# A change to a kernel

A Trainium2 kernel in raw Bass. Each change is traced through the code before it is run; then its result is given, and at the end why.

## The inputs

From the reference program:

~~~python
kernel_name = 'mk_xattn_ffn_d2_seqx_r8_d925c9'
~~~

The reference program's inputs, by name, type and shape:

~~~text
x: float32 [4, 512, 128]
ctx_1024: float32 [4, 77, 128]
L0_xattn_conv_w: float32 [4, 128, 128]
L0_xattn_conv_b: float32 [128]
L0_ffn_routing_W: float32 [8, 128]
L0_ffn_expert_bias: float32 [8]
L0_ffn_sW1: float32 [128, 64]
L0_ffn_sb1: float32 [64]
L0_ffn_sW2: float32 [64, 128]
L0_ffn_sb2: float32 [128]
L0_ffn_rW1: float32 [8, 128, 64]
L0_ffn_rb1: float32 [8, 64]
L0_ffn_rW2: float32 [8, 64, 128]
L0_ffn_rb2: float32 [8, 128]
L1_xattn_Wq: float32 [128, 128]
L1_xattn_bq: float32 [128]
L1_xattn_Wk: float32 [128, 128]
L1_xattn_bk: float32 [128]
L1_xattn_Wv: float32 [128, 128]
L1_xattn_bv: float32 [128]
L1_xattn_Wo: float32 [128, 128]
L1_xattn_bo: float32 [128]
L1_ffn_W_exp: float32 [128, 512]
L1_ffn_b_exp: float32 [512]
L1_ffn_up_weights: float32 [9, 256, 2, 2]
L1_ffn_up_bias: float32 [512]
L1_ffn_down_weights: float32 [9, 256, 2, 2]
L1_ffn_W_con: float32 [512, 128]
L1_ffn_b_con: float32 [128]
L1_ffn_down_bias: float32 [128]
~~~

## The kernel

This version passes the check below. Parts that the changes do not touch are left out, as marked.

~~~python
from contextlib import ExitStack
import concourse.bass as bass
from concourse import mybir
F32 = mybir.dt.float32
F32R = mybir.dt.float32r
BF16 = mybir.dt.bfloat16
ALU = mybir.AluOpType
ACT = mybir.ActivationFunctionType
AX = mybir.AxisListType
P = 128
EPS = 1e-5
def two_layer_block(nc, inp, out):
    x, ctx_in = inp["x"], inp["ctx_1024"]
    B, S, D = x.shape
    C = ctx_in.shape[1]
    NT = S // P
    RATE = inp["L0_xattn_conv_w"].shape[0]
    HALF = S // 2
    TC = (C - RATE) // RATE + 1
    E, HE = inp["L0_ffn_rb1"].shape
    NJ = E * HE // P
    HID = inp["L1_ffn_W_exp"].shape[1]
    NH = HID // P
    HEADS = 16
    HD = D // HEADS
    NG = D // 32
    HG = HEADS // NG
    SCALE = float(HD) ** -0.5
    NB = 3
    CUT1 = HALF - TC - P
    CUT3 = S - C - 3 * P
    CW = 96
    ctx = ExitStack()
    with ctx:
        def sb(name, shape, dt=F32):
            return ctx.enter_context(nc.sbuf_tensor(name, shape, dt))
        def sem(name):
            return ctx.enter_context(nc.semaphore(name))
        X = sb("X", [P, B, NT, D])
        XS = sb("XS", [P, B, NT, D])
# ... lines 41 to 64 left out
        phalf = sb("phalf", [P, NT, 2])
        ident = sb("ident", [P, P])
        identb = sb("identb", [P, P], BF16)
        rows = sb("rows", [32, P])
# ... lines 69 to 104 left out
        KR = sb("KR", [96, NG, B * C], F32R)
        hm = sb("hm", [96, HG])
        ones_p = sb("ones_p", [P, HG, C])
        KS = sb("KS", [P, NG, B, HG, C], F32R)
        VA = sb("VA", [C, B, HEADS, 32])
# ... lines 110 to 112 left out
        QS = sb("QS", [P, 2, NG, S], F32R)
        nm = sb("nm", [P, NT, HEADS])
        mx = sb("mx", [P, NT, NG, 32], F32R)
        mT = sb("mT", [P, 2, S], F32R)
        pe_ = sil[0:C, :, :]
        pring = 4
        US = sb("US", [P, 2, NG, S])
# ... lines 120 to 123 left out
        BW = sb("BW", [P, 3, 12, 2, 2])
        M = sb("M", [P, 2, 3, 8, 8])
# ... lines 126 to 128 left out
        MR = sb("MR", [P, 3, 2, NH, 8])
# ... lines 130 to 135 left out
        U = sb("U", [P, 2, NH, D + 2])
        V = sb("V", [P, 2, NH, D])
        wup = sb("wup", [P, HID])
        bup = sb("bup", [P, NH])
        ge = g
        bank = [ctx.enter_context(nc.psum_tensor(f"bank{i}", [P, S], F32)) for i in range(8)]
        bw_dram = nc.dram_tensor("bw_dram", (2, 4, 24, 32), F32, kind="Internal").ap()
        mid_dram = nc.dram_tensor("mid_dram", (8, P, 8), F32, kind="Internal").ap()
        mh_dram = nc.dram_tensor("mh_dram", (3, 2, HID, 8), F32, kind="Internal").ap()
        names = """ld_xc ld_conv ld_rows ld_w1 ld_w2 ld_bc ld_cx ld_wa ld_wk ld_wv ld_wexp ld_wcon bw_sorted ld_bw
        rows_z ident_ready consts_ready masks_ready cols_ps cols_ready pool_step dve_step act_step
        conv_ve conv_rstd conv_nrm conv_tp conv_T conv_ps s0_ve s0_ready x1_done
        ve_ready rstd_ready ln_nrm tp_ps nT_ready logits_ps lg_ready compared ln_ready sp_ready
        beats_ready a_ready cnat_z comb_ready combT_ps cT_ready combT_ready hid_ps silu_done gate_ps gated y_ps x2_done
        cxT_ps cxT_ready k_ps kf_ready k_split KR_ready KS_ready KS_ones v_ps VA_z VA_ready
        q_ps qf_ready q_split a_ps max_done mx_z mx_ready mT_ps mT_ready
        s_ps exp_done pv_done us_ready ut_ps an_ready anT_ps aT_ready o_ps bo_added x3_done
        ones_ready M_ready mid_stored M_sorted MR_ready G_ready wexpT_ps bf_ps bf_ready wup_ps wup_ready bup_ready
        hid1_ps gelu_done y1_ps bfin_sum bfin_added x4_done stored""".split()
        s = {n: sem(n) for n in names}
        ld_x = [sem("ld_x_first"), sem("ld_x_rest")]
        ld_xs = [sem("ld_xs_first"), sem("ld_xs_rest")]
        ld_Q = [[sem(f"ld_Q{u}{q}") for q in range(NG)] for u in range(2)]
        ld_M = [sem(f"ld_M{u}") for u in range(2)]
        block = ctx.enter_context(nc.Block())
        R_RB1, R_SB1, R_BQ, R_BK, R_BE, R_UB, R_RW = 0, 4, 5, 6, 7, 11, 15
        NR = R_RW + E
        UT_BANKS = (0, 1, 1, 0)
        UT_SLOTS = (9, 10, 12, 13)
        GATE_BANKS = (4, 5, 2, 3)
        BF_SLOTS = (9, 11, 14)
        def T_BANK(k):
            return 0 if k < 2 * B else 2 if k == 2 * B else 4 + k % 2
        @block.sync
        def _(sp_):
            dma = sp_.dma_start
            def load_shifted(b0, b1):
                bs = slice(b0, b1)
                for t in range(2):
                    dma(XS[:, bs, t, :], x[bs, TC + P * t:TC + P * t + P, :].rearrange("b p d -> p b d")).then_inc(ld_xs[b0 > 0], 16)
                dma(XS[:, bs, 2, :], x[bs, HALF + C:HALF + C + P, :].rearrange("b p d -> p b d")).then_inc(ld_xs[b0 > 0], 16)
                dma(XS[0:CUT3, bs, 3, :], x[bs, HALF + C + P:S, :].rearrange("b p d -> p b d")).then_inc(ld_xs[b0 > 0], 16)
                dma(XS[CUT3:P, bs, 3, :], ctx_in[bs, :, :].rearrange("b p d -> p b d")).then_inc(ld_xs[b0 > 0], 16)
            def load_stream(b0, b1):
                dma(X[:, b0:b1, :, :].rearrange("p b t d -> p (b t) d"),
                    x[b0:b1].rearrange("b (t p) d -> p (b t) d", p=P)).then_inc(ld_x[b0 > 0], 16)
            def row(name):
                return inp[name].rearrange("(a d) -> a d", a=1)
            for b in range(B):
                dma(xc[TC * b:TC * b + TC, :, :],
                    x[b, HALF:HALF + TC * RATE, :].rearrange("(j r) d -> j r d", r=RATE)).then_inc(s["ld_xc"], 16)
            load_shifted(0, 1)
            load_stream(0, 1)
            dma(convw[:, :, :], inp["L0_xattn_conv_w"].rearrange("r i o -> i r o")).then_inc(s["ld_conv"], 16)
# ... lines 190 to 210 left out
            W = [inp["L1_ffn_up_weights"], inp["L1_ffn_down_weights"]]
# ... lines 212 to 230 left out
            sp_.wait_ge(s["k_split"], 1)
            for gq in range(NG):
                r = slice(32 * gq, 32 * gq + 32)
                for at, src in ((0, kh), (32, kl), (64, kh)):
                    dma(KR[at:at + 32, gq, :].bitcast(F32), src[r, :].bitcast(F32)).then_inc(s["KR_ready"], 16)
            sp_.wait_ge(s["M_ready"], 1)
            dma(mid_dram.rearrange("i p j -> p i j"), Mo[:, 1, :, :]).then_inc(s["mid_stored"], 16)
# ... lines 238 to 243 left out
                mid_dram.rearrange("i (n c) j -> n i (c j)", c=8)).then_inc(s["M_sorted"], 16)
            sp_.wait_ge(s["M_sorted"], 16 * 4)
            for d in range(3):
                dma(MR[:, d, :, :, :].rearrange("p u t j -> p (u t) j"),
                    mh_dram[d].rearrange("u (t p) j -> p (u t) j", p=P)).then_inc(s["MR_ready"], 16)
            def stack_q(b, gq):
                u = b % 2
                sp_.wait_ge(s["q_split"], b + 1)
                if b >= 2:
                    sp_.wait_ge(s["exp_done"], HEADS * (b - 2) + HG * (gq + 1))
                r = slice(32 * gq, 32 * gq + 32)
                for at, src in ((0, qh), (32, qh), (64, ql)):
                    dma(QS[at:at + 32, u, gq, :].bitcast(F32), src[r, u, :].bitcast(F32)).then_inc(ld_Q[u][gq], 16)
            def stack_max(b):
                u = b % 2
                sp_.wait_ge(s["mT_ready"], b + 1)
                if b >= 2:
                    sp_.wait_ge(s["exp_done"], HEADS * (b - 1))
                for gq in range(NG):
                    dma(QS[96:128, u, gq, :].bitcast(F32), mT[32 * gq:32 * gq + 32, u, :].bitcast(F32)).then_inc(ld_M[u], 16)
            for gq in range(NG):
                stack_q(0, gq)
            for b in range(-1, B):
                if b + 2 < B:
                    stack_q(b + 2, 0)
                    stack_q(b + 2, 1)
                if b + 1 < B:
                    stack_max(b + 1)
                if b + 2 < B:
                    stack_q(b + 2, 2)
                    stack_q(b + 2, 3)
            for b in range(B):
                sp_.wait_ge(s["x4_done"], b + 1)
                dma(out[b].rearrange("(t p) d -> p t d", p=P), X[:, b, :, :]).then_inc(s["stored"], 16)
            sp_.wait_ge(s["stored"], 16 * B)
        @block.gpsimd
        def _(pool):
            gp = nc.gpsimd
            n = [0]
            def step(ins):
                n[0] += 1
                ins.then_inc(s["pool_step"], 1)
                pool.wait_ge(s["pool_step"], n[0])
            gp.memset(rows[:, :], 0.0).then_inc(s["rows_z"], 1)
            step(gp.memset(ident[:, :], 0.0))
            gp.affine_select(out=ident[:, :], in_=ident[:, :], compare_op=ALU.not_equal, fill=1.0, base=0,
                             pattern=[[-1, P]], channel_multiplier=1).then_inc(s["ident_ready"], 1)
            gp.memset(cpad[:, :, :, :], 0.0).then_inc(s["consts_ready"], 1)
            gp.memset(mhalf[:, :], -0.5)
            gp.memset(phalf[:, :], 0.5)
            gp.memset(raw[:, :], 0.0)
            step(gp.memset(keep[:, :], 1.0))
            gp.memset(keep[:, 1:2], 0.0)
            gp.memset(keep[:, 3:4], 0.0)
# ... lines 298 to 303 left out
            def shift_scales(b):
                u = b % 2
                pool.wait_ge(s["s0_ve"], b + 1)
                if b >= 2:
                    pool.wait_ge(s["x1_done"], b - 1)
                gp.tensor_tensor(smean[:, u, :], smv[:, u, :, 0], keep[:, :], ALU.mult)
                step(gp.tensor_tensor(srs[:, u, :], sve[:, u, :], mhalf[:, :], ALU.pow))
                step(gp.tensor_tensor(srs[:, u, :], srs[:, u, :], keep[:, :], ALU.mult))
                gp.tensor_tensor(srs[:, u, :], srs[:, u, :], raw[:, :], ALU.add).then_inc(s["s0_ready"], 1)
            def rstd_of(k):
                pool.wait_ge(s["ve_ready"], k + 1)
                gp.tensor_tensor(rstd[:, k % 2, :], ve[:, k % 2, :], mhalf[:, :], ALU.pow).then_inc(s["rstd_ready"], 1)
            def count_beaten(b):
                pool.wait_ge(s["compared"], b + 1)
                step(gp.tensor_tensor(ties[:, :, :, :].rearrange("p t e f -> p t (e f)"),
                                      ties[:, :, :, :].rearrange("p t e f -> p t (e f)"),
                                      tri[:, :, :].rearrange("p e f -> p (e f)").unsqueeze(1).broadcast_to((P, NT, E * E)), ALU.mult))
                gp.tensor_tensor(beats[:, :, :, :].rearrange("p t e f -> p (t e f)"),
                                 beats[:, :, :, :].rearrange("p t e f -> p (t e f)"),
                                 ties[:, :, :, :].rearrange("p t e f -> p (t e f)"), ALU.add).then_inc(s["beats_ready"], 1)
            def roots_of(b):
                pool.wait_ge(s["sp_ready"], b + 1)
                gp.tensor_tensor(roots[:, :, :], top[:, :, 0:2], phalf[:, :, :], ALU.pow).then_inc(s["a_ready"], 1)
# ... lines 327 to 338 left out
            def block_stage(m):
# ... lines 340 to 344 left out
                for d in range(3):
                    Mi = M[:, src, d, :, :].rearrange("p i (h c l) -> p i h c l", c=2, l=lo)
                    Wm = BW[:, d, m::3, :, :] if d == 1 else BW[:, d, 4 * m:4 * m + 4, :, :]
                    for r in range(2):
                        for c, t_ in ((0, pa), (1, pb)):
# ... lines 350 to 353 left out
                for d in range(3):
                    Mn = M[:, dst, d, :, :].rearrange("p i (h c l) -> p i h c l", c=2, l=lo)
                    for r in range(2):
                        a_ = pa[:, r, d, :].rearrange("p (i h l) -> p i h l", i=8, l=lo)
                        b_ = pb[:, r, d, :].rearrange("p (i h l) -> p i h l", i=8, l=lo)
                        last = gp.tensor_tensor(Mn[:, :, :, r, :], a_, b_, ALU.add)
                step(last)
            def blocks_out():
                step(gp.tensor_copy(Mo[0:64, :, :, :].rearrange("p d i j -> p (d i j)"), M[0:64, 1, :, :, :].rearrange("p d i j -> p (d i j)")))
                for d in range(3):
                    last = gp.tensor_copy(Mo[64:128, d, :, :], M[64:128, 1, d, :, :].rearrange("p i j -> p j i"))
                last.then_inc(s["M_ready"], 1)
                pool.wait_ge(s["M_ready"], 1)
            def head_keys(gqs):
                pool.wait_ge(s["KR_ready"], 16 * 3 * NG)
                pool.wait_ge(s["masks_ready"], 1)
                for gq in gqs:
                    for b in range(B):
                        gp.tensor_tensor(KS[0:96, gq, b, :, :],
                                         KR[:, gq, C * b:C * b + C].bitcast(F32).unsqueeze(1).broadcast_to((96, HG, C)),
                                         hm[:, :].unsqueeze(2).broadcast_to((96, HG, C)), ALU.mult).then_inc(s["KS_ready"], 1)
            def digit_matrix(u, d):
                for t in range(NH):
# ... lines 377 to 380 left out
                    elif d == 1:
                        for b6 in range(2):
                            last = gp.tensor_tensor(G1[:, u, t, 64 * b6:64 * b6 + 64].rearrange("p (j k) -> p j k", k=8),
                                                    MR[:, 1, u, t, :].unsqueeze(2).broadcast_to((P, 8, 8)),
                                                    mk1[:, b6, :].unsqueeze(1).broadcast_to((P, 8, 8)), ALU.mult)
                    else:
                        last = gp.tensor_tensor(G2[:, u, t, :, :].rearrange("p v (c k) -> p (v c) k", k=64),
                                                MR[:, 2, u, t, :].unsqueeze(2).broadcast_to((P, 8, 64)),
                                                mk2[:, :].unsqueeze(1).broadcast_to((P, 8, 64)), ALU.mult)
                last.then_inc(s["G_ready"], 1)
            def add_row(b, k, row_, done):
                pool.wait_ge(s["ln_nrm"], k)
                gp.tensor_tensor(X[:, b, :, :], X[:, b, :, :], row_[:, :].unsqueeze(1).broadcast_to((P, NT, D)),
                                 ALU.add).then_inc(s[done], 1)
# ... lines 395 to 444 left out
        def _(act_):
            sc = nc.scalar
            n = [0]
            def step(ins):
                n[0] += 1
                ins.then_inc(s["act_step"], 1)
                act_.wait_ge(s["act_step"], n[0])
            def copy_nT(k):
                act_.wait_ge(s["tp_ps"], k + 1)
                sc.copy(nT[:, k % 2, :], bank[T_BANK(k)][:, :]).then_inc(s["nT_ready"], 1)
            def copy_q(b):
                act_.wait_ge(s["q_ps"], b + 1)
                if b >= 1:
                    act_.wait_ge(s["q_split"], b)
                sc.activation(qf[:, :], bank[min(b, 1)][:, :], ACT.Identity, bias=cols[:, R_BQ:R_BQ + 1]).then_inc(s["qf_ready"], 1)
# ... lines 460 to 469 left out
            for b in range(B):
# ... lines 471 to 475 left out
                for j in range(NJ + 1):
                    if b == 0 and j == 2:
                        act_.wait_ge(s["k_ps"], 1)
                        sc.activation(kf[:, :], bank[7][:, 0:B * C], ACT.Identity, bias=cols[:, R_BK:R_BK + 1]).then_inc(s["kf_ready"], 1)
                    if b and j == NJ:
                        copy_nT(b + 1)
                    act_.wait_ge(s["hid_ps"], (NJ + 1) * b + j + 1)
                    hb = bank[2 + ((NJ + 1) * b + j) % 2]
                    if j < NJ:
                        if b >= 1:
                            act_.wait_ge(s["gated"], NJ * (2 * b - 1) + j + 1)
                        sc.activation(sil[:, j, :], hb[:, :], ACT.Silu,
                                      bias=cols[:, R_RB1 + j:R_RB1 + j + 1]).then_inc(s["silu_done"], 1)
                    else:
                        if b >= 2:
                            act_.wait_ge(s["y_ps"], b - 1)
# ... lines 492 to 498 left out
                if b >= 2:
                    if b == B - 1:
                        copy_q(0)
                    act_.wait_ge(s["ones_ready"], 1)
                    for gq in (2 * b - 4, 2 * b - 3):
                        last = sc.copy(KS[96:128, gq, :, :, :].rearrange("p b i c -> p b (i c)"),
                                       ones_p[96:128, :, :].rearrange("p i c -> p (i c)").unsqueeze(1).broadcast_to((32, B, HG * C)))
                    last.then_inc(s["KS_ones"], 1)
# ... lines 507 to 509 left out
            def copy_butterfly(c):
                k, part = divmod(c, 3)
                act_.wait_ge(s["bf_ps"], c + 1)
                if part < 2:
                    sc.copy(U[:, (k + 1) % 2, 2 * part:2 * part + 2, :],
                            bank[2 + part][:, 0:2 * (D + 2)].rearrange("p (t d) -> p t d", t=2)).then_inc(s["bf_ready"], 1)
                else:
                    sc.copy(V[:, (k + 1) % 2, :, :], bank[2][:, :].rearrange("p (t d) -> p t d", t=NH)).then_inc(s["bf_ready"], 1)
            def weights_of(h):
                act_.wait_ge(s["s_ps"], h + 1)
                if h >= 4:
                    act_.wait_ge(s["pv_done"], h - 3)
                sc.activation(pe_[:, h % 4, :], bank[4 + h % 2][0:C, :], ACT.Exp, scale=SCALE).then_inc(s["exp_done"], 1)
            def copy_values(q):
                act_.wait_ge(s["pv_done"], HG * (q + 1))
                if q >= 2 * NG:
                    act_.wait_ge(s["ut_ps"], NT * (q // NG - 1))
                sc.copy(US[:, q // NG % 2, q % NG, :], bank[6 + q % 2][:, :]).then_inc(s["us_ready"], 1)
            for b in range(-1, B):
                for i in range(HEADS):
                    if b >= 0:
                        h = HEADS * b + i
                        weights_of(h)
                        if h >= HG and h % HG == 1:
                            copy_values(h // HG - 1)
                    if i == 1 and b + 2 < B:
                        copy_nT(B + b + 2)
                    if i == 3 and b + 2 < B:
                        copy_q(b + 2)
                    if i == 8 and b + 1 < B:
                        act_.wait_ge(s["mT_ps"], b + 2)
                        if b >= 1:
                            act_.wait_ge(ld_M[(b + 1) % 2], 16 * NG * ((b + 1) // 2))
                        sc.copy(mT[:, (b + 1) % 2, :], bank[0][:, :]).then_inc(s["mT_ready"], 1)
                    if b <= 1 and i in BF_SLOTS:
                        copy_butterfly(3 * (b + 1) + BF_SLOTS.index(i))
                    if b == 2 and i == 9:
                        act_.wait_ge(s["wup_ps"], 1)
                        sc.copy(wup[:, :], bank[2][:, :]).then_inc(s["wup_ready"], 1)
                    if i == 8 and b == B - 1:
                        copy_nT(2 * B)
                    if i == 15 and b >= 1:
                        act_.wait_ge(s["anT_ps"], b)
                        sc.copy(aT[:, (b - 1) % 2, :], bank[0][:, :]).then_inc(s["aT_ready"], 1)
            copy_values(NG * B - 1)
            def gelu(k):
                act_.wait_ge(s["hid1_ps"], k + 1)
                if k == 0:
                    act_.wait_ge(s["bup_ready"], 1)
                b, j = divmod(k, NH)
                if b >= 2:
                    act_.wait_ge(s["y1_ps"], b - 1)
                sc.activation(ge[:, b % 2, j, :], bank[2 + k % 2][:, :], ACT.Gelu, bias=bup[:, j:j + 1]).then_inc(s["gelu_done"], 1)
            for j in range(NH):
                gelu(j)
            act_.wait_ge(s["anT_ps"], B)
            sc.copy(aT[:, (B - 1) % 2, :], bank[0][:, :]).then_inc(s["aT_ready"], 1)
            for b in range(1, B):
                copy_nT(2 * B + b)
                for j in range(NH):
                    gelu(NH * b + j)
        @block.vector
        def _(dve):
            v = nc.vector
            n = [0]
            def step(ins):
                n[0] += 1
                ins.then_inc(s["dve_step"], 1)
                dve.wait_ge(s["dve_step"], n[0])
            def moments(src, st, mv_, ve_, ready):
                for t in range(NT):
                    last = v.bn_stats(st[:, t, :], src(t))
                step(last)
                for t in range(NT):
                    last = v.bn_aggr(mv_[:, t, :], st[:, t, :])
                step(last)
                v.tensor_scalar(ve_, mv_[:, :, 1], EPS, None, ALU.add).then_inc(s[ready], 1)
            def shift_moments(b):
                dve.wait_ge(ld_xs[b > 0], 80)
                if b >= 2:
                    dve.wait_ge(s["x1_done"], b - 1)
                moments(lambda t: XS[:, b, t, :], stat[:, :, :], smv[:, b % 2, :, :], sve[:, b % 2, :], "s0_ve")
            def shift_add(b):
# ... lines 593 to 599 left out
                if b == 0:
                    dve.wait_ge(s["conv_ps"], 1)
                    v.tensor_tensor(X[:, 0, 1, :], X[:, 0, 1, :], bank[4][:, 0:D], ALU.add).then_inc(s["x1_done"], 1)
                else:
                    v.tensor_tensor(X[:, b, 1, :], X[:, b, 1, :], comp[:, b, :], ALU.add).then_inc(s["x1_done"], 1)
                dve.wait_ge(s["x1_done"], b + 1)
            def stream_moments(b, k):
                moments(lambda t: X[:, b, t, :], stat[:, :, :], mv[:, k % 2, :, :], ve[:, k % 2, :], "ve_ready")
            def scale_rows(b, k):
                u = k % 2
                dve.wait_ge(s["rstd_ready"], k + 1)
                if k >= 2:
                    dve.wait_ge(s["tp_ps"], k - 1)
                for t in range(NT):
                    last = v.tensor_scalar(nrm[:, u, t, :], X[:, b, t, :], mv[:, u, t, 0:1], rstd[:, u, t:t + 1], ALU.subtract, ALU.mult)
                last.then_inc(s["ln_nrm"], 1)
            def normalise(b, k):
                stream_moments(b, k)
                scale_rows(b, k)
            def logits(b):
                dve.wait_ge(s["logits_ps"], b + 1)
                if b == 0:
                    dve.wait_ge(s["ld_rows"], 16 * 8)
                else:
                    dve.wait_ge(s["beats_ready"], b)
                step(v.tensor_tensor(lg[:, :, :], bank[0][:, 0:NT * E].rearrange("p (t e) -> p t e", e=E),
# ... lines 626 to 632 left out
            def softplus(b):
                dve.wait_ge(s["ln_ready"], b + 1)
                v.scalar_tensor_tensor(out=sp[:, :, :], in0=lg[:, :, :], scalar=0.0, in1=rt[:, :, :],
                                       op0=ALU.max, op1=ALU.add)
                step(v.tensor_scalar(res[:, 0, :, :], el[:, :, :], 1.0, -1.0, ALU.add, ALU.add))
                step(v.tensor_tensor(res[:, 1, :, :], el[:, :, :], res[:, 0, :, :], ALU.subtract))
                step(v.tensor_tensor(sp[:, :, :], sp[:, :, :], res[:, 1, :, :], ALU.add))
                if b >= 1:
                    dve.wait_ge(s["a_ready"], b)
                for t in range(NT):
                    last = v.max(top[:, t, :], sp[:, t, :])
                last.then_inc(s["sp_ready"], 1)
            def combine(b):
# ... lines 646 to 648 left out
                if b == 0:
                    dve.wait_ge(s["cnat_z"], 1)
                else:
                    dve.wait_ge(s["combT_ps"], b)
                comb = cnat[:, :, HE:HE + E]
# ... lines 654 to 661 left out
                v.tensor_tensor(c24[:, :, 2, :], res[:, 0, :, :], c24[:, :, 1, :], ALU.subtract).then_inc(s["comb_ready"], 1)
            def split_q(b):
                u = b % 2
                dve.wait_ge(s["qf_ready"], b + 1)
                if b >= 2:
                    for gq in range(NG):
                        dve.wait_ge(ld_Q[u][gq], 48 * (b // 2))
                step(v.tensor_copy(qh[:, u, :], qf[:, :]))
                v.tensor_tensor(ql[:, u, :], qf[:, :], qh[:, u, :].bitcast(F32), ALU.subtract).then_inc(s["q_split"], 1)
            def gate(b, half):
                for j in range(NJ):
                    if half == 0:
                        dve.wait_ge(s["gate_ps"], NJ * b + j + 1)
                        dve.wait_ge(s["silu_done"], (NJ + 1) * b + j + 1)
                        if b >= 2:
                            dve.wait_ge(s["y_ps"], b - 1)
                    c = slice(HALF * half, HALF * half + HALF)
                    v.tensor_tensor(g[:, b % 2, j, c], sil[:, j, c], bank[GATE_BANKS[j]][:, c], ALU.mult).then_inc(s["gated"], 1)
            def add_to_stream(b, src, done):
                v.tensor_tensor(X[:, b, :, :].rearrange("p t d -> p (t d)"), X[:, b, :, :].rearrange("p t d -> p (t d)"),
                                src[:, :], ALU.add).then_inc(s[done], 1)
            def add_y(b):
                dve.wait_ge(s["y_ps"], b + 1)
                add_to_stream(b, bank[6], "x2_done")
            dve.wait_ge(s["ident_ready"], 1)
            v.tensor_copy(identb[:, :], ident[:, :])
            v.tensor_reduce(mk0[:, :], ident[:, :].rearrange("p (k j) -> p k j", j=8), axis=AX.X, op=ALU.add)
            v.tensor_reduce(mk1[:, :, :], ident[:, :].rearrange("p (b j k) -> p b k j", b=2, k=8), axis=AX.X, op=ALU.add)
            v.tensor_tensor(mk2[:, :], ident[:, 0:64], ident[:, 64:128], ALU.add)
            v.tensor_reduce(hm[:, :], ident[0:96, :].rearrange("p (b i d) -> p i b d", b=NG, d=HD), axis=AX.XY, op=ALU.add)
            step(v.tensor_reduce(sel8[:, :], ident[0:NB * E, 0:NB * E].rearrange("p (s e) -> p e s", s=NB), axis=AX.X, op=ALU.add))
            v.tensor_copy(sel[:, :, :], sel8[:, :].unsqueeze(2).broadcast_to((NB * E, E, HE))).then_inc(s["masks_ready"], 1)
            dve.wait_ge(s["ld_xc"], 16 * B)
# ... lines 695 to 700 left out
            shift_add(0)
            normalise(0, 0)
            shift_moments(1)
            dve.wait_ge(s["conv_ps"], B)
            step(v.tensor_copy(comp[:, 1:B, :].rearrange("p b d -> p (b d)"), bank[6][:, D:B * D]))
            for b in range(B):
                logits(b)
                softplus(b)
                if b + 1 < B:
                    shift_add(b + 1)
                else:
                    dve.wait_ge(s["x2_done"], 1)
                stream_moments((b + 1) % B, b + 1)
                if b >= 1:
                    scale_rows((b + 1) % B, b + 1)
                    add_y(b - 1)
                combine(b)
                if b == 0:
                    scale_rows(b + 1, b + 1)
                if b == 0:
                    dve.wait_ge(s["v_ps"], 1)
                    dve.wait_ge(s["ld_wv"], 32)
                    dve.wait_ge(s["VA_z"], 1)
                    for b_ in range(B):
                        last = v.tensor_tensor(VA[:, b_, :, 0:HD], bank[5][0:C, D * b_:D * b_ + D].rearrange("p (h d) -> p h d", d=HD),
                                               bvb[0:C, :].rearrange("p (h d) -> p h d", d=HD), ALU.add)
                    last.then_inc(s["VA_ready"], 1)
# ... lines 728 to 730 left out
                if b == B - 1:
                    split_q(0)
                gate(b, 1)
                if b == 0:
                    shift_moments(b + 2)
                if b == 0:
                    dve.wait_ge(s["kf_ready"], 1)
                    step(v.tensor_copy(kh[:, :], kf[:, :]))
                    v.tensor_tensor(kl[:, :], kf[:, :], kh[:, :].bitcast(F32), ALU.subtract).then_inc(s["k_split"], 1)
            def maximum(b, k):
                gq, t = divmod(k, NT)
                k = NT * NG * b + k
                dve.wait_ge(s["a_ps"], k + 1)
                v.tensor_reduce(nm[:, t, HG * gq:HG * gq + HG], bank[2 + k % 2][:, 0:HG * C].rearrange("p (i c) -> p i c", i=HG),
                                axis=AX.X, op=ALU.max, negate=True).then_inc(s["max_done"], 1)
            def split_max(b):
                dve.wait_ge(s["max_done"], NT * NG * (b + 1))
                if b == 0:
                    dve.wait_ge(s["mx_z"], 1)
                else:
                    dve.wait_ge(s["mT_ps"], b)
                nm_ = nm[:, :, :].rearrange("p t (q i) -> p t q i", i=HG)
                step(v.tensor_copy(mx[:, :, :, 0:HG], nm_))
                v.tensor_tensor(mx[:, :, :, HG:2 * HG], nm_, mx[:, :, :, 0:HG].bitcast(F32), ALU.subtract).then_inc(s["mx_ready"], 1)
            def divide(b, t):
                dve.wait_ge(s["ut_ps"], NT * b + t + 1)
                if b >= 1:
                    dve.wait_ge(s["anT_ps"], b)
                pt = bank[UT_BANKS[t]][:, :].rearrange("p (h c) -> p h c", c=32)
                step(v.reciprocal(rec[:, t % 2, :], pt[:, :, HD]))
                v.tensor_tensor(an[:, t, :].rearrange("p (h d) -> p h d", d=HD), pt[:, :, 0:HD],
                                rec[:, t % 2, :].unsqueeze(2).broadcast_to((P, HEADS, HD)), ALU.mult).then_inc(s["an_ready"], 1)
            def add_o(b):
                dve.wait_ge(s["o_ps"], b + 1)
                dve.wait_ge(s["bo_added"], b + 1)
                add_to_stream(b, bank[1], "x3_done")
            dve.wait_ge(s["x2_done"], 2)
            normalise(1, B + 1)
            add_y(B - 1)
            for b in range(-1, B):
                for i in range(8):
                    if b + 1 < B:
                        maximum(b + 1, 2 * i)
                        maximum(b + 1, 2 * i + 1)
                    if i == 2 and b >= 2:
                        add_o(b - 2)
                    if i == 5 and b + 2 < B:
                        split_q(b + 2)
                if b + 1 < B:
                    split_max(b + 1)
                if b == B - 1:
                    for b_ in range(2):
                        dve.wait_ge(s["x3_done"], b_ + 1)
                        normalise(b_, 2 * B + b_)
                if b >= 1:
                    divide(b - 1, 0)
                    divide(b - 1, 1)
                if b == 2:
                    dve.wait_ge(s["bf_ready"], 1 + 8)
                    v.tensor_tensor(bup[:, :], U[:, 1, :, D], cols[:, R_UB:R_UB + NH], ALU.add).then_inc(s["bup_ready"], 1)
                if b + 3 < B:
                    dve.wait_ge(s["x2_done"], b + 4)
                    normalise(b + 3, B + b + 3)
                if b >= 1:
                    divide(b - 1, 2)
                    divide(b - 1, 3)
            add_o(B - 2)
            for t in range(NT):
                divide(B - 1, t)
            add_o(B - 1)
            for b in range(B):
                if b + 2 < B:
                    dve.wait_ge(s["x3_done"], b + 3)
                    normalise(b + 2, 2 * B + b + 2)
                dve.wait_ge(s["y1_ps"], b + 1)
                dve.wait_ge(s["bfin_added"], b + 1)
                add_to_stream(b, bank[6 + b % 2], "x4_done")
        @block.tensor
        def _(pe):
            mm, tp = nc.tensor.matmul, nc.tensor.transpose
            def compress(b):
                cb = bank[6 if b else 4]
                for r in range(RATE):
                    mm(cb[:, P * b:P * b + P], cpad[:, b, r, :], convw[:, r, :], start=(r == 0), stop=False)
                mm(cb[:, P * b:P * b + P], convm[:, :], convb[:, :], start=False, stop=True).then_inc(s["conv_ps"], 1)
            pe.wait_ge(s["ident_ready"], 1)
            pe.wait_ge(s["conv_nrm"], 1)
            for r in range(RATE):
                last = tp(bank[5][:, r * B * TC:(r + 1) * B * TC], xcn[:, r, :], ident[0:B * TC, 0:B * TC])
            last.then_inc(s["conv_tp"], 1)
            pe.wait_ge(s["ld_conv"], 32)
            pe.wait_ge(s["conv_T"], 1)
            compress(0)
            pe.wait_ge(s["ld_rows"], 16 * 8)
            tp(bank[7][:, 0:NR], rows[0:NR, :], ident[0:NR, 0:NR]).then_inc(s["cols_ps"], 1)
            pe.wait_ge(s["ld_cx"], 16)
            for b_ in range(B):
                last = tp(bank[5][:, C * b_:C * b_ + C], cx[:, b_, :], ident[0:C, 0:C])
            last.then_inc(s["cxT_ps"], 1)
            compress(1)
            compress(2)
            def transposed_rows(k):
                pe.wait_ge(s["ln_nrm"], k + 1)
                for t in range(NT):
                    last = tp(bank[T_BANK(k)][:, P * t:P * t + P], nrm[:, k % 2, t, :], ident[:, :])
                last.then_inc(s["tp_ps"], 1)
            def route(b):
                pe.wait_ge(s["nT_ready"], b + 1)
                if b == 0:
                    pe.wait_ge(s["cols_ready"], 1)
                for t in range(NT):
                    last = mm(bank[0][:, E * t:E * t + E], nT[:, b % 2, P * t:P * t + P], cols[:, R_RW:R_RW + E], start=True, stop=True)
                last.then_inc(s["logits_ps"], 1)
            def query(b):
                pe.wait_ge(s["nT_ready"], B + b + 1)
                if b == 0:
                    pe.wait_ge(s["ld_wa"], 32)
                mm(bank[min(b, 1)][:, :], wq[:, :], nT[:, (B + b) % 2, :], start=True, stop=True).then_inc(s["q_ps"], 1)
# ... lines 849 to 851 left out
            for b in range(B):
# ... lines 853 to 855 left out
                for j in range(NJ + 1):
                    if b == 0 and j == 2:
                        pe.wait_ge(s["ld_wk"], 16)
                        pe.wait_ge(s["cxT_ready"], 1)
                        mm(bank[7][:, 0:B * C], wk[:, :], cxT[:, :], start=True, stop=True).then_inc(s["k_ps"], 1)
                    if b == 0 and j == NJ:
                        pe.wait_ge(s["ld_wv"], 32)
                        for b_ in range(B):
                            last = mm(bank[5][0:C, D * b_:D * b_ + D], cxT[:, C * b_:C * b_ + C], wv[:, :], start=True, stop=True)
                        last.then_inc(s["v_ps"], 1)
                    if b and j == NJ:
                        pe.wait_ge(s["compared"], b + 1)
                        transposed_rows(b + 1)
                    k = (NJ + 1) * b + j
                    m = P if j < NJ else HE
                    if j >= 2:
                        pe.wait_ge(s["silu_done"], k - 1)
                    mm(bank[2 + k % 2][0:m, :], w1[:, P * j:P * j + m], nT[:, u, :], start=True, stop=True).then_inc(s["hid_ps"], 1)
                pe.wait_ge(s["comb_ready"], b + 1)
                if b == 0:
                    pe.wait_ge(s["masks_ready"], 1)
                    pe.wait_ge(s["x1_done"], 2)
                else:
                    pe.wait_ge(s["x2_done"], b)
                for t in range(NT):
                    tp(bank[1][0:CW, P * t:P * t + P], cnat[:, t, :], ident[:, :])
                    last = tp(bank[6][0:NB * E, P // 2 * t:P // 2 * t + P // 2].bitcast(BF16), c24[:, t, :, :].rearrange("p s e -> p (s e)"), identb[:, :])
                last.then_inc(s["combT_ps"], 1)
                if 1 <= b < B - 1:
# ... lines 885 to 895 left out
                if b == 1:
                    pe.wait_ge(s["ld_wexp"], 16)
                    pe.wait_ge(s["kf_ready"], 1)
                    for t in range(NH):
                        last = tp(bank[7][:, P * t:P * t + P], wexp[:, P * t:P * t + P], ident[:, :])
                    last.then_inc(s["wexpT_ps"], 1)
                if b == 0:
# ... lines 903 to 908 left out
                for t in range(NT):
                    for j in [NJ] + list(range(NJ)):
                        kk = P if j < NJ else HE + E + 1
                        if t % 2 == 0 and j < NJ:
                            pe.wait_ge(s["gated"], NJ * (2 * b + t // 2) + j + 1)
                        last = mm(bank[6][:, P * t:P * t + P], g[0:kk, u, j, P * t:P * t + P], w2[0:kk, j, :],
                                  start=(j == NJ), stop=(j == NJ - 1))
                last.then_inc(s["y_ps"], 1)
            def butterfly(c):
                k, part = divmod(c, 3)
                if part == 0:
                    pe.wait_ge(s["max_done"], NT * NG * (k + 1))
                    pe.wait_ge(s["bf_ready"], 1 + max(3 * k - 1, 0))
                    pe.wait_ge(s["G_ready"], 2 * k + 1)
                if part == 2:
                    pe.wait_ge(s["G_ready"], 2 * k + 2)
                    pe.wait_ge(s["bf_ready"], 1 + 3 * k + 1)
                    if k == 0:
                        pe.wait_ge(s["ld_wcon"], 16)
                up = part < 2
                src, d = (U[:, k % 2, :, :], k) if up else (V[:, k % 2, :, :], 2 - k)
                w, o = (D + 2, bank[2 + part]) if up else (D, bank[2])
                for i, t in enumerate((2 * part, 2 * part + 1) if up else range(NH)):
                    for t_ in (range(NH) if d == 2 else (t,)):
                        m = G2[:, 1 - up, t_, t, :] if d == 2 else (G0, G1)[d][:, 1 - up, t, :]
                        last = mm(o[:, w * i:w * i + w], m, src[:, t_, :], start=(t_ == 0 or d < 2), stop=(t_ == NH - 1 or d < 2))
                last.then_inc(s["bf_ps"], 1)
            def score(b, k):
                gq, t = divmod(k, NT)
                u = b % 2
                if k == 0 and b == 0:
                    pe.wait_ge(s["gated"], 2 * NJ * B)
                if k == 0 and b:
                    pe.wait_ge(s["bf_ready"], 1 + 3 * b)
                if t == 0:
                    pe.wait_ge(ld_Q[u][gq], 48 * (b // 2 + 1))
                    pe.wait_ge(s["KS_ready"], B * gq + b + 1)
                k += NT * NG * b
                if k >= 2:
                    pe.wait_ge(s["max_done"], k - 1)
                mm(bank[2 + k % 2][:, 0:HG * C], QS[0:96, u, gq, P * t:P * t + P],
                   KS[0:96, gq, b, :, :].rearrange("p i c -> p (i c)"), start=True, stop=True).then_inc(s["a_ps"], 1)
            def shifted_score(h):
                b, i = divmod(h, HEADS)
                gq = i // HG
                if i == 0:
                    pe.wait_ge(ld_M[b % 2], 16 * NG * (b // 2 + 1))
                if h == 0:
                    pe.wait_ge(s["KS_ones"], 2)
                    pe.wait_ge(s["x2_done"], B)
                if h >= 2:
                    pe.wait_ge(s["exp_done"], h - 1)
                mm(bank[4 + h % 2][0:C, :], KS[:, gq, b, i % HG, :], QS[:, b % 2, gq, :], start=True, stop=True).then_inc(s["s_ps"], 1)
            def weighted(h):
                b, i = divmod(h, HEADS)
                q, at = h // HG, 32 * (h % HG)
                pe.wait_ge(s["exp_done"], h + 1)
                if q >= 2:
                    pe.wait_ge(s["us_ready"], q - 1)
                mm(bank[6 + q % 2][at:at + 32, :], VA[:, b, i, :], pe_[:, h % 4, :], start=True, stop=True).then_inc(s["pv_done"], 1)
            def rows_of_values(b, t):
                pe.wait_ge(s["us_ready"], NG * (b + 1))
                if t >= 2:
                    pe.wait_ge(s["an_ready"], NT * b + 4 - t)
                if t == 1 and b:
                    pe.wait_ge(s["x3_done"], b)
                if t == 1 and b + 3 < B:
                    pe.wait_ge(s["qf_ready"], b + 4)
                if t == 0 and b + 2 < B:
                    pe.wait_ge(s["mT_ready"], b + 3)
                for gq in range(NG):
                    last = tp(bank[UT_BANKS[t]][:, P * gq:P * gq + P], US[:, b % 2, gq, P * t:P * t + P], ident[:, :])
                last.then_inc(s["ut_ps"], 1)
            def attended(b):
                pe.wait_ge(s["an_ready"], NT * (b + 1))
                for t in range(NT):
                    last = tp(bank[0][:, P * t:P * t + P], an[:, t, :], ident[:, :])
                last.then_inc(s["anT_ps"], 1)
            def project(b):
                pe.wait_ge(s["aT_ready"], b + 1)
                for t in range(NT):
                    last = mm(bank[1][:, P * t:P * t + P], aT[:, b % 2, P * t:P * t + P], wo[:, :], start=True, stop=True)
                last.then_inc(s["o_ps"], 1)
            def maxima_by_rows(b):
                pe.wait_ge(s["mx_ready"], b + 1)
                for t in range(NT):
                    last = tp(bank[0][:, P * t:P * t + P], mx[:, t, :, :].bitcast(F32).rearrange("p q c -> p (q c)"), ident[:, :])
                last.then_inc(s["mT_ps"], 1)
            def expand(k):
                b, j = divmod(k, NH)
                pe.wait_ge(s["nT_ready"], 2 * B + b + 1)
                if k >= 2:
                    pe.wait_ge(s["gelu_done"], k - 1)
                mm(bank[2 + k % 2][:, :], wup[:, P * j:P * j + P], nT[:, b % 2, :], start=True, stop=True).then_inc(s["hid1_ps"], 1)
            for b in range(-1, B):
                for i in range(HEADS):
                    if b >= 0:
                        h = HEADS * b + i
                        shifted_score(h)
                    if i < 8 and b + 1 < B:
                        score(b + 1, 2 * i)
                    if b >= 0 and h >= 2:
                        weighted(h - 2)
                    if i < 8 and b + 1 < B:
                        score(b + 1, 2 * i + 1)
                    if b + 2 < B and i == 1:
                        if b == -1:
                            pe.wait_ge(s["qf_ready"], 1)
                        transposed_rows(B + b + 2)
                    if b + 2 < B and i == 3:
                        query(b + 2)
                    if i == 8 and b + 1 < B:
                        maxima_by_rows(b + 1)
                    if b <= 1 and i in BF_SLOTS:
                        butterfly(3 * (b + 1) + BF_SLOTS.index(i))
                    if b == 2 and i == 9:
                        pe.wait_ge(s["bf_ready"], 1 + 9)
                        for t in range(NH):
                            last = tp(bank[2][:, P * t:P * t + P], U[:, 1, t, 0:D], ident[:, :])
                        last.then_inc(s["wup_ps"], 1)
                    if i == 1 and b >= 2:
                        project(b - 2)
                    if b >= 1:
                        if i in UT_SLOTS:
                            rows_of_values(b - 1, UT_SLOTS.index(i))
                        if i == 15:
                            attended(b - 1)
                    if b == B - 1:
                        if i == 8:
                            transposed_rows(2 * B)
                        if i == 10:
                            expand(0)
                            expand(1)
            weighted(HEADS * B - 2)
            weighted(HEADS * B - 1)
            project(B - 2)
            rows_of_values(B - 1, 0)
            rows_of_values(B - 1, 1)
            expand(2)
            rows_of_values(B - 1, 2)
            rows_of_values(B - 1, 3)
            expand(3)
            attended(B - 1)
            transposed_rows(2 * B + 1)
            project(B - 1)
            for b in range(B):
                if b:
                    for j in range(NH):
                        expand(NH * b + j)
                    if b + 1 < B:
# ... lines 1059 to 1067 left out
def kernel(**inputs):
# ... lines 1069 to 1073 left out
    for name, a in inputs.items():
        a = np.ascontiguousarray(a)
        arrays[f"in_{name}"] = a
        aps[name] = nc.dram_tensor(f"in_{name}", a.shape, mybir.dt.from_np(a.dtype), kind="ExternalInput").ap()
    shape = arrays["in_x"].shape
    out = nc.dram_tensor("out_x", shape, F32, kind="ExternalOutput").ap()
# ... lines 1080 to 1083 left out
~~~

## The check

Each version is built for the chip and then run in the instruction-level simulator with its race detector on. The run must end, and the outputs must be finite and agree with the reference within bounds. A version can fail by a data race, a semaphore race, a deadlock, NaN or inf, wrong values, a read of memory that it has not written, or a refusal by the build. The simulator fills memory that was never written with NaN and refuses most reads of bytes that still belong to an earlier tile.

## Change 1, to the kernel above

~~~diff
--- before.py
+++ after.py
@@ -160,10 +160,11 @@
         block = ctx.enter_context(nc.Block())
         R_RB1, R_SB1, R_BQ, R_BK, R_BE, R_UB, R_RW = 0, 4, 5, 6, 7, 11, 15
         NR = R_RW + E
-        UT_BANKS = (0, 1, 1, 0)
-        UT_SLOTS = (9, 10, 12, 13)
+        A_SLOTS = (0, 0, 1, 2, 2, 3, 4, 4, 5, 6, 6, 7, 7, 8, 9, 9)
+        MT_SLOT = 10
+        UT_SLOTS = (5, 6, 8, 9)
         GATE_BANKS = (4, 5, 2, 3)
-        BF_SLOTS = (9, 11, 14)
+        BF_SLOTS = (11, 13, 15)
         def T_BANK(k):
             return 0 if k < 2 * B else 2 if k == 2 * B else 4 + k % 2
         @block.sync
@@ -264,14 +265,14 @@
             for gq in range(NG):
                 stack_q(0, gq)
             for b in range(-1, B):
-                if b + 2 < B:
+                if 0 <= b < B - 2:
                     stack_q(b + 2, 0)
                     stack_q(b + 2, 1)
                 if b + 1 < B:
                     stack_max(b + 1)
                 if b + 2 < B:
-                    stack_q(b + 2, 2)
-                    stack_q(b + 2, 3)
+                    for gq in range(2 if b >= 0 else 0, NG):
+                        stack_q(b + 2, gq)
             for b in range(B):
                 sp_.wait_ge(s["x4_done"], b + 1)
                 dma(out[b].rearrange("(t p) d -> p t d", p=P), X[:, b, :, :]).then_inc(s["stored"], 16)
@@ -536,14 +537,14 @@
                         copy_nT(B + b + 2)
                     if i == 3 and b + 2 < B:
                         copy_q(b + 2)
-                    if i == 8 and b + 1 < B:
+                    if i == MT_SLOT and b + 1 < B:
                         act_.wait_ge(s["mT_ps"], b + 2)
                         if b >= 1:
                             act_.wait_ge(ld_M[(b + 1) % 2], 16 * NG * ((b + 1) // 2))
                         sc.copy(mT[:, (b + 1) % 2, :], bank[0][:, :]).then_inc(s["mT_ready"], 1)
                     if b <= 1 and i in BF_SLOTS:
                         copy_butterfly(3 * (b + 1) + BF_SLOTS.index(i))
-                    if b == 2 and i == 9:
+                    if b == 2 and i == MT_SLOT + 1:
                         act_.wait_ge(s["wup_ps"], 1)
                         sc.copy(wup[:, :], bank[2][:, :]).then_inc(s["wup_ready"], 1)
                     if i == 8 and b == B - 1:
@@ -756,7 +757,7 @@
                 dve.wait_ge(s["ut_ps"], NT * b + t + 1)
                 if b >= 1:
                     dve.wait_ge(s["anT_ps"], b)
-                pt = bank[UT_BANKS[t]][:, :].rearrange("p (h c) -> p h c", c=32)
+                pt = bank[t % 2][:, :].rearrange("p (h c) -> p h c", c=32)
                 step(v.reciprocal(rec[:, t % 2, :], pt[:, :, HD]))
                 v.tensor_tensor(an[:, t, :].rearrange("p (h d) -> p h d", d=HD), pt[:, :, 0:HD],
                                 rec[:, t % 2, :].unsqueeze(2).broadcast_to((P, HEADS, HD)), ALU.mult).then_inc(s["an_ready"], 1)
@@ -765,35 +766,35 @@
                 dve.wait_ge(s["bo_added"], b + 1)
                 add_to_stream(b, bank[1], "x3_done")
             dve.wait_ge(s["x2_done"], 2)
-            normalise(1, B + 1)
+            stream_moments(1, B + 1)
             add_y(B - 1)
             for b in range(-1, B):
-                for i in range(8):
-                    if b + 1 < B:
-                        maximum(b + 1, 2 * i)
-                        maximum(b + 1, 2 * i + 1)
+                for i in range(MT_SLOT):
+                    for k in range(NT * NG):
+                        if A_SLOTS[k] == i and b + 1 < B:
+                            maximum(b + 1, k)
+                    if i == 0 and b == -1:
+                        scale_rows(1, B + 1)
                     if i == 2 and b >= 2:
                         add_o(b - 2)
-                    if i == 5 and b + 2 < B:
+                    if i == 5 and 0 <= b < B - 2:
                         split_q(b + 2)
+                    if i in UT_SLOTS and b >= 1:
+                        divide(b - 1, UT_SLOTS.index(i))
                 if b + 1 < B:
                     split_max(b + 1)
                 if b == B - 1:
                     for b_ in range(2):
                         dve.wait_ge(s["x3_done"], b_ + 1)
                         normalise(b_, 2 * B + b_)
-                if b >= 1:
-                    divide(b - 1, 0)
-                    divide(b - 1, 1)
+                if b == -1:
+                    split_q(b + 2)
                 if b == 2:
                     dve.wait_ge(s["bf_ready"], 1 + 8)
                     v.tensor_tensor(bup[:, :], U[:, 1, :, D], cols[:, R_UB:R_UB + NH], ALU.add).then_inc(s["bup_ready"], 1)
                 if b + 3 < B:
                     dve.wait_ge(s["x2_done"], b + 4)
                     normalise(b + 3, B + b + 3)
-                if b >= 1:
-                    divide(b - 1, 2)
-                    divide(b - 1, 3)
             add_o(B - 2)
             for t in range(NT):
                 divide(B - 1, t)
@@ -969,18 +970,18 @@
             def rows_of_values(b, t):
                 pe.wait_ge(s["us_ready"], NG * (b + 1))
                 if t >= 2:
-                    pe.wait_ge(s["an_ready"], NT * b + 4 - t)
+                    pe.wait_ge(s["an_ready"], NT * b + t - 1)
                 if t == 1 and b:
                     pe.wait_ge(s["x3_done"], b)
                 if t == 1 and b + 3 < B:
                     pe.wait_ge(s["qf_ready"], b + 4)
-                if t == 0 and b + 2 < B:
-                    pe.wait_ge(s["mT_ready"], b + 3)
                 for gq in range(NG):
-                    last = tp(bank[UT_BANKS[t]][:, P * gq:P * gq + P], US[:, b % 2, gq, P * t:P * t + P], ident[:, :])
+                    last = tp(bank[t % 2][:, P * gq:P * gq + P], US[:, b % 2, gq, P * t:P * t + P], ident[:, :])
                 last.then_inc(s["ut_ps"], 1)
             def attended(b):
                 pe.wait_ge(s["an_ready"], NT * (b + 1))
+                if b + 2 < B:
+                    pe.wait_ge(s["mT_ready"], b + 3)
                 for t in range(NT):
                     last = tp(bank[0][:, P * t:P * t + P], an[:, t, :], ident[:, :])
                 last.then_inc(s["anT_ps"], 1)
@@ -991,6 +992,8 @@
                 last.then_inc(s["o_ps"], 1)
             def maxima_by_rows(b):
                 pe.wait_ge(s["mx_ready"], b + 1)
+                if b >= 2:
+                    pe.wait_ge(s["an_ready"], NT * (b - 2) + 3)
                 for t in range(NT):
                     last = tp(bank[0][:, P * t:P * t + P], mx[:, t, :, :].bitcast(F32).rearrange("p q c -> p (q c)"), ident[:, :])
                 last.then_inc(s["mT_ps"], 1)
@@ -1005,23 +1008,22 @@
                     if b >= 0:
                         h = HEADS * b + i
                         shifted_score(h)
-                    if i < 8 and b + 1 < B:
-                        score(b + 1, 2 * i)
+                    ks = [k for k in range(NT * NG) if A_SLOTS[k] == i and b + 1 < B]
+                    for k in ks[:1]:
+                        score(b + 1, k)
                     if b >= 0 and h >= 2:
                         weighted(h - 2)
-                    if i < 8 and b + 1 < B:
-                        score(b + 1, 2 * i + 1)
+                    for k in ks[1:]:
+                        score(b + 1, k)
                     if b + 2 < B and i == 1:
                         if b == -1:
                             pe.wait_ge(s["qf_ready"], 1)
                         transposed_rows(B + b + 2)
                     if b + 2 < B and i == 3:
                         query(b + 2)
-                    if i == 8 and b + 1 < B:
-                        maxima_by_rows(b + 1)
                     if b <= 1 and i in BF_SLOTS:
                         butterfly(3 * (b + 1) + BF_SLOTS.index(i))
-                    if b == 2 and i == 9:
+                    if b == 2 and i == MT_SLOT + 1:
                         pe.wait_ge(s["bf_ready"], 1 + 9)
                         for t in range(NH):
                             last = tp(bank[2][:, P * t:P * t + P], U[:, 1, t, 0:D], ident[:, :])
@@ -1031,8 +1033,10 @@
                     if b >= 1:
                         if i in UT_SLOTS:
                             rows_of_values(b - 1, UT_SLOTS.index(i))
-                        if i == 15:
-                            attended(b - 1)
+                    if i == MT_SLOT and b + 1 < B:
+                        maxima_by_rows(b + 1)
+                    if b >= 1 and i == 15:
+                        attended(b - 1)
                     if b == B - 1:
                         if i == 8:
                             transposed_rows(2 * B)
~~~

### Trace

**Step 1. The diff, hunk by hunk.**
- Constants: `UT_BANKS` goes. `A_SLOTS` and `MT_SLOT = 10` arrive, `UT_SLOTS` becomes (5, 6, 8, 9), and `BF_SLOTS` becomes (11, 13, 15).
- SP: at b = -1 all four `stack_q(1, gq)` follow `stack_max(0)`. This touches `QS`, `ld_Q`, `ld_M`.
- ACT: the mT copy moves to i = 10 and the wup copy to i = 11 (banks 0 and 2).
- DVE `divide`: reads `bank[t % 2]`.
- DVE loop: ten slots. `scale_rows(1, B + 1)` moves into slot 0, `divide` into slots 5, 6, 8, 9, and `split_q(1)` after `split_max(0)`.
- PE `rows_of_values`: `bank[t % 2]`, wait `an_ready >= NT*b + t - 1`; the `mT_ready` wait moves to `attended`.
- PE `maxima_by_rows`: new `an_ready` wait for b >= 2.
- PE loop: scores follow `A_SLOTS`; `maxima_by_rows` goes to i = 10 and the wup transposes to i = 11.

**Step 2. Sizes.** `KS_ones` must reach 2, is incremented once per ACT trip b >= 2, and serves NG = 4 groups by pairs, so B = 4. There are 16 score steps, NT * NG = 16, so NT = 4. `A_SLOTS` has 16 entries with last slot 9, inside `range(MT_SLOT)`. Every k is therefore scored and reduced once.

**Step 3. Block -1.** Does delaying `scale_rows(1, 5)` stall anything? PE at i = 0 issues scores 0 and 1. At i = 1 it issues score 2, which needs `max_done >= 1`, then `transposed_rows(5)`, which needs `ln_nrm >= 6`. DVE does maxima 0 and 1, then `scale_rows(1, 5)`, giving ln_nrm = 6. `split_q(1)` waits `qf_ready >= 2`, and its `query(1)` is at PE i = 3. SP's `stack_max(0)` waits `mT_ready >= 1`, which does not need `split_q(1)`. Block -1 advances.

**Step 4. Score banks against butterflies.** Butterfly part 0 waits `max_done >= NT * NG * (k + 1)`, so banks 2 and 3 are drained. The next block's first score waits `bf_ready >= 1 + 3*b`; for score block 3 that is 10, which is one initial count plus nine copies. At b = 2, i = 11, the wup transposes into bank 2 follow `maxima_by_rows(3)`, which waits `mx_ready >= 4`, and `split_max` had waited for all maxima.

**Step 5. Bank 0, block 1.** `transposed_rows(7)` at i = 1 uses bank 0. `query(3)` at i = 3 waits `nT_ready >= 8`, so the ACT read is over before `rows_of_values(0, 0)` at i = 5. `rows_of_values(0, 2)` waits `an_ready >= 1`, meaning divide 0 has read bank 0. `maxima_by_rows(2)` waits `an_ready >= 3`, covering divide 2. `attended(0)` waits `an_ready >= 4` and `mT_ready >= 3`, covering the mT copy. In block 2, `project(0)` at i = 1 waits `aT_ready >= 1` before rows reuse bank 0 at i = 5.

**Step 6. Bank 1.** `rows_of_values(0, 1)` waits `qf_ready >= 4`, closing query 3's read. `rows_of_values(0, 3)` waits `an_ready >= 2`, closing divide 1. In block 2, `rows_of_values(1, 1)` waits `x3_done >= 1`; DVE's `add_o(0)` runs at slot 2, and PE's `project(0)` is at i = 1. The bank has an ordering line at each reuse.

**Step 7. Interleaved maxima and divides in block 1.** PE score 9 at i = 6 needs `max_done` for k = 7, and score 10 needs k = 8. DVE performs maximum 8 at slot 5, then `split_q(3)` and `divide(0, 0)`. That divide needs `ut_ps >= 1` from PE i = 5, already issued after score 8. Slots 6, 8 and 9 have the same relation: each divide needs rows issued in the same PE slot, and those rows need only earlier divides or scores. No cycle in blocks 1 and 2.

**Step 8. Block 3, the last trip.** There are no scores here (b + 1 = 4). DVE runs `add_o(1)` at slot 2, then `divide(2, 0)`, `(2, 1)`, `(2, 2)`, `(2, 3)` at slots 5, 6, 8, 9. Only after that loop comes `if b == B - 1:` with `normalise(b_, 2 * B + b_)`, that is `normalise(0, 8)`. Formerly normalise stood ahead of all four divides.

PE at i = 8 issues `rows_of_values(2, 2)`, and then the unchanged lines `if i == 8:` / `transposed_rows(2 * B)`. That function opens with `pe.wait_ge(s["ln_nrm"], k + 1)`, here 9. `rows_of_values(2, 3)` belongs to i = 9, after this wait on the same queue.

Question: can `ln_nrm` be 9 by then? Its increments come from `scale_rows`: k = 0; k = 1 to 4 in the routing loop; k = 5 in slot 0 of block -1; k = 6 and 7 from `normalise(b + 3, B + b + 3)` at b = -1 and 0. That makes 8. The ninth is `normalise(0, 8)`.

Question: can DVE reach it? `divide(2, 3)` waits `ut_ps >= 4*2 + 3 + 1 = 12`. PE has issued four rows in block 1, four in block 2, and three in block 3: 11. The twelfth is `rows_of_values(2, 3)`, behind the `ln_nrm` wait.

So PE waits for ln_nrm 9 from DVE, while DVE waits for ut_ps 12 from PE. Both waits sit in program order on their own queues, so no timing escapes the cycle.

**Step 9. Remaining engines in block 3.** ACT at i = 8 waits in `copy_nT(8)` for `tp_ps >= 9`, which only the blocked transposes give. Pool's rstd help cannot start, since `ve_ready` for k = 8 comes from the same unreached normalise. Nothing else increments `ut_ps`.

**Step 10. Other checks.** The changed instructions keep their engines and operand forms; only banks and order move, so no new build rule or space is involved. Left-out lines include parts of combine, logits and shift_add; none is needed for the cycle, which is in printed lines.

**Step 11. Forecast.** Blocks -1 to 2 show ordered reuse and progress. At i = 8 of block 3 the run should stop for ever: PE on `ln_nrm` 9, DVE on `ut_ps` 12. It is certain on every schedule, and no earlier race was found to outrank it.

Verdict before the run: it deadlocks (chance of passing: 3 in 100).

### Result

The version deadlocked.

~~~text
DeadlockException: Deadlock detected!
simulate(): machine quiescent with 24 timeline(s) still parked — deadlock:
  core 0 I-1688: parked on SemWait { wait: SyncWait { sync_type: semaphore, id: 179, ant_name: Some("ut_ps"), wait_mode: sem_ge_imm, wait_value: Some(12), wait_reg: None }, receive_overhead_ns: 11 }
  core 0 I-224: parked on SemWait { wait: SyncWait { sync_type: semaphore, id: 203, ant_name: Some("x4_done"), wait_mode: sem_ge_imm, wait_value: Some(1), wait_reg: None }, receive_overhead_ns: 0 }
  core 0 I-2762: parked on SemWait { wait: SyncWait { sync_type: semaphore, id: 134, ant_name: Some("ln_nrm"), wait_mode: sem_ge_imm, wait_value: Some(9), wait_reg: None }, receive_overhead_ns: 29 }
  core 0 I-491: parked on SemWait { wait: SyncWait { sync_type: semaphore, id: 132, ant_name: Some("ve_ready"), wait_mode: sem_ge_imm, wait_value: Some(9), wait_reg: None }, receive_overhead_ns: 35 }
[cut]
~~~

## Trying a fix

Step 8 found this: PE is parked on `ln_nrm` 9, DVE on `ut_ps` 12; `ve_ready` 9 and `x4_done` 1 follow. `transposed_rows(2 * B)` must come behind the last row step, so it moves to `MT_SLOT` with its ACT copy, keeping the early divides.

~~~diff
--- before.py
+++ after.py
@@ -548,5 +548,5 @@
                         act_.wait_ge(s["wup_ps"], 1)
                         sc.copy(wup[:, :], bank[2][:, :]).then_inc(s["wup_ready"], 1)
-                    if i == 8 and b == B - 1:
+                    if i == MT_SLOT and b == B - 1:
                         copy_nT(2 * B)
                     if i == 15 and b >= 1:
@@ -1039,5 +1039,5 @@
                         attended(b - 1)
                     if b == B - 1:
-                        if i == 8:
+                        if i == MT_SLOT:
                             transposed_rows(2 * B)
                         if i == 10:
~~~

PE now issues `rows_of_values(2, 3)` at i = 9, giving `ut_ps` 12 before it waits for `ln_nrm` 9; DVE can finish its divides and reach `normalise(0, 8)`. At i = 10 the transposes still precede `expand(0)`, and ACT has produced the exponentials that PE needs. Bank 2 was drained in block 2. The remaining risk is a second fault in the interleaving or in the left-out Pool order, which the deadlock hid. Chance of passing: 87 in 100.

The patched version passed the check.

The pass confirms that PE, ACT and DVE get through block 3 with the transposes and their copy at `MT_SLOT`; the patched version was not run on a chip. It cures the cycle and keeps the early divides. It gives up the lead of two slots that the transposes had over `expand(0)`. "must come behind the last row step" is too strong: `normalise(0, 2 * B)` ahead of the blocked divide also breaks the cycle.

## Why change 1 failed

The rule comes from the code: two in-order queues must not each hold, behind a wait, the increment for which the other waits. Before the change `normalise(0, 2 * B)` stood ahead of all of block 3's divides on DVE, so PE's transposes at `i == 8` depended on none of them.

A chip would hang too (not run): the Trainium skill's architecture page gives each engine its own instruction stream, synchronised only through semaphores.

The trace in hindsight. Step 8 decided it, with its two counts and the order on each queue; step 9's account of Pool holds as well. One clause is too narrow: step 7 says the rows need only earlier divides or scores, but `rows_of_values` also waits `us_ready`, and at t == 1 `qf_ready` or `x3_done`; its finding of no cycle in blocks 1 and 2 stands. The bank 0 and bank 1 reuse in steps 5 and 6 is supported by the patched version's pass, in the simulator only.

To carry over. When work on one in-order queue moves ahead of another item on it, check each wait of the moved work against the partner queue's order: the awaited increment must not sit behind a wait for the item just postponed, with the last trip traced separately.
